# A change to a kernel

A Trainium2 kernel in raw Bass. Each change is traced through the code before it is run; then its result is given, and at the end why.

## The inputs

From the reference program:

~~~python
kernel_name = 'mk_adaln_ffn_d2_seqx_r4_3d198b'
~~~

The reference program's inputs, by name, type and shape:

~~~text
x: float32 [32, 64, 1024]
cond_128: float32 [32, 128]
fside_S_0: float32 [64]
L0_cond_W0: float32 [128, 128]
L0_cond_b0: float32 [128]
L0_cond_W1: float32 [128, 128]
L0_cond_b1: float32 [128]
L0_cond_W2: float32 [128, 8]
L0_cond_b2: float32 [8]
L0_cond_weight: float32 [8, 64, 64, 1]
L0_cond_bias_k: float32 [8, 64]
L0_ffn_weight: float32 [1024, 1024]
L0_ffn_bias: float32 [1024]
L0_ffn_gate_w: float32 [8, 1024]
L0_ffn_in_channel_scale: float32 [8, 1024]
L0_ffn_out_channel_scale: float32 [8, 1024]
L1_cond_weight: float32 [64, 16, 9]
L1_cond_c_weight: float32 [64, 128]
L1_ffn_W: float32 [1024, 1024]
L1_ffn_b: float32 [1024]
L1_ffn_Wq: float32 [256, 1024]
L1_ffn_Wk: float32 [256, 1024]
L1_ffn_A: float32 [8, 16, 1024]
L1_ffn_Bm: float32 [8, 1024, 16]
~~~

## The kernel

This version passes the check below. Parts that the changes do not touch are left out, as marked.

~~~python
from contextlib import ExitStack
import concourse.bass as bass
from concourse import mybir
F32 = mybir.dt.float32
F32R = mybir.dt.float32r
ALU = mybir.AluOpType
ACT = mybir.ActivationFunctionType
AX = mybir.AxisListType
P = 128
B, S, H = 32, 64, 1024
TILES = B * S // P
PAIRS = TILES // 2
L8 = H // P
HALF = 512
E = 8
K8 = 8
R = 16
DK = 32
GROUPS, CG, TAPS = 4, 16, 9
NBG = 2 * GROUPS
NB = P + 1
NQK = 2 * E * DK
NA = E * R
NH = (NQK + NA) // 2
NW = 2 * NH + HALF
EP = 32
C_W0, C_CT, C_B0, C_B1 = 0, 128, 160, 161
C_W1, C_W2, C_CW = 162, 290, 298
C_GATE, C_ID, C_SEL = 362, 618, 746
C_RLO, C_SLO, C_SSG = 754, 755, 756
C_END = 757
PRODUCTS = ((0, 0), (0, 1), (1, 0))
TURN_AT, BLOCK_AT, SUM_AT, CONV0_AT = 7, 18, 26, 8
SIGNS_FIRST = 4
LORA_AT = 11
R_B2, R_FS, R_BK = 0, 8, 72
R_HALF, R_TILE, R_END = 136, 264, 392
def adaln_ffn_kernel(nc, x, consts, rows, mix, wsign, scales, bias0, toep, wearly, wlate, bm, bias1, out):
    x1_dram = nc.dram_tensor("x1_scratch", (TILES * P, H), F32, kind="Internal").ap()
    rows_dram = nc.dram_tensor("token_rows_scratch", (2, B, S), F32, kind="Internal").ap()
    aggb_row = rows_dram[0:1].rearrange("a b s -> a (b s)")
    ctx_row = rows_dram[1:2].rearrange("a b s -> a (b s)")
    ctx = ExitStack()
    with ctx:
        def sb(name, shape, dt=F32):
            return ctx.enter_context(nc.sbuf_tensor(name, shape, dt))
        def sem(name):
            return ctx.enter_context(nc.semaphore(name))
        def sems(name):
            return [sem(f"{name}{p}") for p in range(2)]
        cst = sb("cst", [P, C_END])
        rws = sb("rws", [64, R_END])
        late = sb("late", [P, 2 * L8 * HALF], F32R)
        early = sb("early", [P, 2, L8, NW], F32R)
        lora = sb("lora", [P, 2, H], F32R)
        band = sb("band", [P, 2 * GROUPS, P])
        late_raw = sb("late_raw", [P, 2, H])
        stage = sb("stage", [P, 2, NW])
        scale_w = sb("scale_w", [P, HALF], F32R)
        parts = sb("parts", [P, 2, 2, L8, P], F32R)
        y_t = sb("y_t", [P, 2, L8, P])
        work = sb("work", [P, 3, H])
        xs = sb("xs", [P, 2, H])
        raw = sb("raw", [P, 2, NBG, NB])
        mix_w = sb("mix_w", [P, S, K8])
        weighted = sb("weighted", [P, S, K8])
        agg = sb("agg", [P, 2, S])
        att_bc = sb("att_bc", [P, TILES, K8])
        bias_bc = sb("bias_bc", [P, H])
        row_bc = sb("row_bc", [P, 2, P])
        routing = sb("routing", [P, P])
        routing_hi = sb("routing_hi", [P, P], F32R)
# ... lines 73 to 78 left out
        hid = sb("hid", [P, 2, B])
        att = sb("att", [B, 64])
        att_t = sb("att_t", [K8, B])
        tok_rows = sb("tok_rows", [B, 2, S])
        signs = late[:, :].rearrange("p (c n) -> p c n", c=L8)
        wlate_s = late[:, :].rearrange("p (a c n) -> p a c n", a=2, c=L8)
        z_t = y_t[:, 0, :, :]
        os_sb = work[:, 0, :]
        resid = work[:, 1:3, :]
        sign_src = [stage[:, 0, 0:H], stage[:, 1, 0:H], late_raw[:, 0, :], late_raw[:, 1, :], os_sb,
                    band[:, :, :].rearrange("p a n -> p (a n)"), resid[:, 0, :], resid[:, 1, :]]
        att_tiles = wh[0:B, :].rearrange("b (t k) -> b t k", t=TILES)
        att_rep = qk[0:K8, :, :].rearrange("k a n -> k (a n)").rearrange("k (b r) -> k b r", b=4)
        late_src = [late_raw[:, 0, :], late_raw[:, 1, :], stage[:, 1, 0:H], xs[:, 0, :]]
        ident = cst[:, C_ID:C_ID + P]
        bank = [ctx.enter_context(nc.psum_tensor(f"bank{k}", [P, HALF], F32)) for k in range(8)]
        consts_loaded = [sem(f"consts_loaded{k}") for k in range(3)]
        rows_loaded = sem("rows_loaded")
        mix_loaded = sem("mix_loaded")
        scales_loaded = sem("scales_loaded")
# ... lines 99 to 110 left out
        ctx_done = sem("ctx_done")
        att_step = sem("att_step")
        att_exp = sem("att_exp")
        att_turned = sem("att_turned")
        att_t_ready = sem("att_t_ready")
        aggb_done = sem("aggb_done")
        tok_rows_ready = sem("tok_rows_ready")
        att_rep_ready = sem("att_rep_ready")
        att_tiled = sem("att_tiled")
        att_spread = sem("att_spread")
        att_bc_ready = sem("att_bc_ready")
        first_rows_done = sem("first_rows_done")
        first_rows_ready = sem("first_rows_ready")
        sign_loaded = [sem(f"sign_loaded{c}") for c in range(L8)]
        signs_ready = sem("signs_ready")
        agg_weighted = sem("agg_weighted")
        agg_ready = sem("agg_ready")
# ... lines 128 to 181 left out
        def tile_rows(dram, t):
            return dram[bass.ds(t * P, P), :]
        @block.sync
        def _(sp):
            def load_x(i, p):
                sp.dma_start(xs[:, p, :], tile_rows(x, 2 * i + p)).then_inc(x_loaded[p], 16)
            def load_row(row, i, p, loaded):
                src = row[0:1, bass.ds((2 * i + p) * P, P)]
                sp.dma_start(row_bc[:, p, :], src.broadcast_to([P, P])).then_inc(loaded[p], 16)
            def load_stage(p, src, n):
                sp.dma_start(stage[:, p, 0:n], src).then_inc(stage_loaded[p], 16)
            def load_consts(k, lo, hi):
                sp.dma_start(cst[:, lo:hi], consts[:, lo:hi]).then_inc(consts_loaded[k], 16)
            def load_sign(c):
                sp.dma_start(sign_src[c], wsign[:, c, :]).then_inc(sign_loaded[c], 16)
            load_consts(0, C_W0, C_W1)
            sp.dma_start(rws[:, :], rows).then_inc(rows_loaded, 16)
            load_consts(2, C_GATE, C_END)
            load_x(0, 0)
            for c in range(3):
                load_sign(c)
            sp.dma_start(bias_bc[:, 0:HALF], scales).then_inc(scales_loaded, 16)
            load_sign(3)
            load_x(0, 1)
            for c in range(4, L8):
                load_sign(c)
            sp.wait_ge(tok_rows_ready, 2)
            sp.dma_start(rows_dram.rearrange("a b s -> b a s"), tok_rows[:, :, :]).then_inc(rows_stored, 16)
            def load_next(i, p, biased):
                sp.wait_ge(y_biased, biased)
                load_x(i, p)
                load_row(aggb_row, i, p, aggb_loaded)
            def load_again(i, p):
                sp.dma_start(resid[:, p, :], tile_rows(x, 2 * i + p)).then_inc(x_again_loaded[p], 16)
            sp.wait_ge(rows_stored, 16)
            load_next(1, 0, 2)
            for p in range(2):
                sp.wait_ge(signs_ready, 7 + p)
                load_again(0, p)
            sp.wait_ge(scale_ready, 1)
            sp.dma_start(bias_bc[:, :], bias0.broadcast_to([P, H])).then_inc(bias0_loaded, 16)
            load_next(1, 1, 4)
            late_pairs = wlate.rearrange("q (k c) n -> k q (c n)", c=2)
# ... lines 225 to 230 left out
            def store_x1(i, p):
                sp.wait_ge(x1_ready, 4 * i + 2 * p + 2)
                sp.dma_start(tile_rows(x1_dram, 2 * i + p), resid[:, p, :]).then_inc(x1_stored[p], 16)
            def replace_x1(i, p):
                store_x1(i, p)
                sp.wait_ge(x1_stored[p], 16 * (i + 1))
                load_again(i + 1, p)
            def next_chunk(i):
                sp.wait_ge(stage_hi[0], i + 1)
                sp.wait_ge(stage_lo[0], i + 1)
                load_stage(0, wearly[:, bass.ds(i + 1, 1), :].rearrange("p a n -> p (a n)"), NW)
# ... lines 242 to 254 left out
            sp.dma_start(stage[:, 1, 0:H], late_pairs[2]).then_inc(late_loaded[2], 16)
            sp.wait_ge(y_done, 2 * TILES - 2)
            sp.dma_start(xs[:, 0, :], late_pairs[3]).then_inc(late_loaded[3], 16)
            for p in range(2):
# ... lines 259 to 262 left out
            def load_raw(i, p):
                sp.wait_ge(x1_stored[p], 16 * (i + 1))
                src = tile_rows(x1_dram, 2 * i + p).rearrange("(n c) (l q) -> l c n q", c=CG, l=L8)
                half = L8 // 2
                for lo in range(2):
                    for l in range(half):
                        part = (lo * half + l) * CG
                        at = 1 - lo
                        sp.dma_start(raw[part:part + CG, p, :, at:at + P],
                                     src[(1 - lo) * half + l]).then_inc(raw_loaded[p], 16)
# ... lines 273 to 275 left out
            replace_x1(last - 1, 1)
            sp.wait_ge(xb_ready, 2 * TILES)
            sp.dma_start(bias_bc[:, :], bias1.broadcast_to([P, H])).then_inc(bias1_loaded, 16)
            store_x1(last, 0)
            store_x1(last, 1)
            def load_resid(i, p):
                sp.dma_start(resid[:, p, :], tile_rows(x1_dram, 2 * i + p)).then_inc(resid_loaded[p], 16)
# ... lines 283 to 285 left out
            def store_out(i, p, both):
                sp.wait_ge(out_ready, both)
                sp.dma_start(tile_rows(out, 2 * i + p), resid[:, p, :]).then_inc(out_stored[p], 16)
# ... lines 289 to 298 left out
            for h in range(2):
                sp.wait_ge(out_ready, 4 * last + 3 + h)
                cols = slice(h * HALF, (h + 1) * HALF)
                sp.dma_start(tile_rows(out, TILES - 1)[:, cols], resid[:, 1, cols]).then_inc(out_stored[1], 16)
            for p in range(2):
                sp.wait_ge(out_stored[p], 16 * (PAIRS + p))
        @block.tensor
        def _(pe):
            mm = nc.tensor.matmul
            pe.wait_ge(consts_loaded[0], 16)
            mm(bank[0][:, 0:B], cst[:, C_W0:C_W0 + P], cst[:, C_CT:C_CT + B], start=True, stop=True).then_inc(mlp_done, 1)
            pe.wait_ge(consts_loaded[1], 16)
            pe.wait_ge(mlp_act, 1)
            mm(bank[0][:, B:2 * B], cst[:, C_W1:C_W1 + P], hid[:, 0, :], start=True, stop=True).then_inc(mlp_done, 1)
            pe.wait_ge(mlp_act, 2)
            mm(bank[2][0:B, 0:K8], hid[:, 1, :], cst[:, C_W2:C_W2 + K8], start=True, stop=True).then_inc(mlp_done, 1)
            mm(bank[7][0:B, 0:S], cst[:, C_CT:C_CT + B], cst[:, C_CW:C_CW + S], start=True, stop=True).then_inc(ctx_done, 1)
            pe.wait_ge(consts_loaded[2], 16)
            pe.wait_ge(att_tiled, 1)
            mm(bank[2][:, 0:P], rws[0:B, R_HALF:R_HALF + P], wh[0:B, :], start=True, stop=True).then_inc(att_spread, 1)
            nc.tensor.transpose(bank[3][0:K8, 0:B], att[:, 32:32 + K8], ident[0:B, 0:B]).then_inc(att_turned, 1)
            bias_k = rws[0:K8, R_BK:R_BK + S]
            pe.wait_ge(att_t_ready, 1)
            mm(bank[5][0:B, 0:S], att_t[:, :], bias_k, start=True, stop=True).then_inc(aggb_done, 1)
            pe.wait_ge(att_rep_ready, 1)
            for b in range(4):
                last = mm(bank[4][:, b * S:(b + 1) * S], att_rep[:, b, :], bias_k, start=True, stop=True)
            last.then_inc(first_rows_done, 1)
            def inputs_of_y(i, p):
                pe.wait_ge(x_loaded[p], 16 * (i + 1))
                pe.wait_ge(agg_ready, 2 * i + p + 1)
            def product_y(i, p):
                for c in range(L8):
                    for b in range(2):
                        for g in range(2):
                            at = c * P + g * S
                            rows = slice(b * S, (b + 1) * S)
                            made = mm(bank[b][g * S:(g + 1) * S, c * S:(c + 1) * S], xs[rows, p, at:at + S],
                                      agg[rows, p, :], start=True, stop=True)
                        if c == L8 - 1:
                            made.then_inc(y_done, 1)
            def product_logits(i, p, first_tile=False):
                pe.wait_ge(y_biased, 4 * i + 2 * p + 2)
                if not first_tile:
                    pe.wait_ge(gate_exp, 2 * i + p)
                for c in range(L8):
                    at = slice(EP * (c % 4), EP * (c % 4) + EP)
                    made = mm(bank[2][at, 0:P], cst[:, C_GATE + c * EP:C_GATE + (c + 1) * EP], y_t[:, p, c, :],
                              start=(c < 4), stop=(c >= 4))
                made.then_inc(logits_made, 1)
            def sum_logits(i, p, first_tile=False):
                pe.wait_ge(logits_copied, 2 * i + p + 1)
                if not first_tile:
                    pe.wait_ge(u_ready, 4 * i + 2 * p - 1)
                mm(bank[2][:, 0:E], logits_t[:, :], cst[:, C_SEL:C_SEL + E], start=True, stop=True).then_inc(logits_done, 1)
            def turn_routing(i, p, first_tile=False):
                pe.wait_ge(routing_ready, 2 * i + p + 1)
                if not first_tile:
                    pe.wait_ge(u_ready, 4 * i + 2 * p)
                nc.tensor.transpose(bank[3][:, 0:P], routing[:, :], ident).then_inc(routing_turned, 1)
            def product_scales(i, p, first_tile=False, copied=1):
                pe.wait_ge(routing_split, 2 * i + p + 1)
                pe.wait_ge(logits_copied, 2 * i + p + copied)
                if not first_tile:
                    pe.wait_ge(out_scale_ready, 4 * i + 2 * p)
                for c in range(4):
                    for h in range(2):
                        rows = slice(32 * h, 32 * h + 32)
                        made = mm(bank[2 + h][:, c * P:(c + 1) * P], scale_w[rows, c * P:(c + 1) * P],
                                  routing_t[rows, :], start=True, stop=True)
                        if c == 3:
                            made.then_inc(in_scale_done, 1)
                    if c < 2:
                        rows = slice(64 + 32 * c, 96 + 32 * c)
                        mm(bank[6 + c][:, :], routing_t[rows, :], scale_w[rows, :], start=True,
                           stop=True).then_inc(out_scale_done, 1)
            def ffn0_step(i, p, k, first_tile=False):
                h, c, a = k // 16, k % 16 // 8 * 4 + k % 4, k % 8 // 4
                if k in (0, 8):
                    pe.wait_ge(u_hi, 4 * i + 2 * p + 1 + k // 8)
                if k in (4, 12):
                    pe.wait_ge(u_lo, 4 * i + 2 * p + 1 + k // 8)
                if k % 16 == 0 and not first_tile:
                    pe.wait_ge(scaled, 4 * i + 2 * p - 1 + h)
                if first_tile and h == 0 and a == 0:
                    pe.wait_ge(signs_ready, c + 1)
                last = mm(bank[4 + h][:, :], parts[:, p, a, c, :], signs[:, c, h * HALF:(h + 1) * HALF],
                          start=(k % 16 == 0), stop=(k % 16 == 15))
                if k % 16 == 15:
                    last.then_inc(ffn0_done, 1)
            inputs_of_y(0, 0)
            product_y(0, 0)
            inputs_of_y(0, 1)
            product_logits(0, 0, True)
            product_y(0, 1)
            sum_logits(0, 0, True)
            turn_routing(0, 0, True)
            pe.wait_ge(scale_ready, 1)
            product_scales(0, 0, True)
            def period0(i, p, one, two=None, three=None):
                for k in range(32):
                    if k == TURN_AT:
                        turn_routing(*one)
                    if k == BLOCK_AT:
                        if three:
                            inputs_of_y(*three)
                        if two:
                            product_logits(*two)
                        if three:
                            product_y(*three)
                        product_scales(*one, copied=2 if two else 1)
                    if k == SUM_AT and two:
                        sum_logits(*two)
                    ffn0_step(i, p, k)
            for k in range(32):
                if k == 6:
                    pe.wait_ge(u_ready, 1)
                    product_logits(0, 1)
                if k == 10:
                    inputs_of_y(1, 0)
                    sum_logits(0, 1)
                    product_y(1, 0)
                if k == 16:
                    turn_routing(0, 1)
                if k == 22:
                    inputs_of_y(1, 1)
                    product_logits(1, 0)
                    product_y(1, 1)
                    product_scales(0, 1, copied=2)
                if k == 28:
                    sum_logits(1, 0)
                ffn0_step(0, 0, k, True)
            period0(0, 1, (1, 0), (1, 1), (2, 0))
            with pe.Fori(1, PAIRS - 2) as i:
# ... lines 433 to 438 left out
            def inputs_of_conv(i, p):
                pe.wait_ge(raw_loaded[p], (i + 1) * (16 * L8))
            def product_conv(p, other):
                low, high = slice(0, S), slice(S, P)
                steps = ((low, 1, slice(0, P)), (high, 0, slice(0, P)), (low, 0, low), (high, 1, high))
                for n in range(NBG):
                    for k, (rows, s, cols) in enumerate(steps):
                        into = (bank[n // 4], bank[other + n // 4])[k % 2]
                        at = (n % 4) * P
                        for g in range(2):
                            last = mm(into[g * S:(g + 1) * S, at + cols.start:at + cols.stop],
                                      raw[rows, p, n, s + g * S:s + (g + 1) * S],
                                      band[rows, s * GROUPS + n % 4, cols], start=(k < 2), stop=(k >= 2))
                        if n % 4 == 3 and k >= 2:
                            last.then_inc(conv_done, 1)
            for k in range(32):
                if k == CONV0_AT:
                    pe.wait_ge(y_biased, 2 * TILES)
                    pe.wait_ge(band_loaded, 16)
                    pe.wait_ge(pads_zeroed, 2)
                    pe.wait_ge(u_ready, 2 * TILES)
                    inputs_of_conv(0, 0)
                    product_conv(0, 2)
                ffn0_step(last_i, 1, k)
            def z_step(dst, w, p, k, close=True):
                c, (a, b) = k // 3, PRODUCTS[k % 3]
                return mm(dst, parts[:, p, a, c, :], w(b, c), start=(k == 0), stop=(close and k == 23))
            def period1(i, p, ni, q, late_ready=None):
                pe.wait_ge(z_hi, 4 * i + 2 * p + 2)
                pe.wait_ge(z_lo, 4 * i + 2 * p + 2)
                for h in range(2):
                    for k in range(24):
                        if h == 1 and k == 12 and ni is not None:
                            inputs_of_conv(ni, q)
                            if late_ready:
                                pe.wait_ge(out_scale_ready, 2 * TILES)
                            else:
                                pe.wait_ge(out_ready, 4 * i + 2 * p)
# ... lines 477 to 480 left out
                if late_ready:
                    pe.wait_ge(scaled, 2 * TILES)
                o = [bank[4 + 2 * p], bank[5 + 2 * p]]
                for k in range(24):
# ... lines 485 to 490 left out
                def add_lora(h):
                    for k, (a, b) in enumerate(PRODUCTS):
                        last = mm(o[h][:, :], wh_t[:, a, :], lora[:, b, h * HALF:(h + 1) * HALF],
                                  start=False, stop=(k == 2))
                    last.then_inc(ffn1_done, 1)
# ... lines 496 to 506 left out
            pe.wait_ge(z_biased, 2)
            pe.wait_ge(u_ready, 2 * TILES)
            period1(0, 0, 0, 1, True)
            def gates(i, p):
                pe.wait_ge(qk_mult, 2 * i + p)
                pe.wait_ge(z_biased, 4 * i + 2 * p + 2)
            gates(0, 1)
            period1(0, 1, 1, 0)
            with pe.Fori(1, PAIRS - 1) as i:
                for p in range(2):
                    gates(i, p)
                    pe.wait_ge(out_ready, 4 * i + 2 * p - 2)
                    period1(i, p, i + p, 1 - p)
            gates(last_i, 0)
            pe.wait_ge(out_ready, 4 * last_i - 2)
            period1(last_i, 0, last_i, 1)
            gates(last_i, 1)
            pe.wait_ge(out_ready, 4 * last_i)
            period1(last_i, 1, None, None)
        @block.scalar
        def _(act):
            do = nc.scalar.activation
            act.dma_start(cst[:, C_W1:C_GATE], consts[:, C_W1:C_GATE]).then_inc(consts_loaded[1], 16)
            act.dma_start(mix_w[:, :, :], mix).then_inc(mix_loaded, 16)
            for k in range(2):
                act.wait_ge(mlp_done, k + 1)
                do(hid[:, k, :], bank[0][:, k * B:(k + 1) * B], ACT.Gelu,
                   bias=cst[:, C_B0 + k:C_B0 + k + 1]).then_inc(mlp_act, 1)
            act.wait_ge(att_step, 2)
            do(att[:, 16:16 + K8], att[:, 0:K8], ACT.Exp, bias=att[:, 8:9], accum_out=att[:, 9:10]).then_inc(att_exp, 1)
            act.wait_ge(att_turned, 1)
            do(att_t[:, :], bank[3][0:K8, 0:B], ACT.Copy).then_inc(att_t_ready, 1)
            do(att_rep[:, :, :], bank[3][0:K8, 0:4].rearrange("k (b a) -> k b a", a=1).broadcast_to([K8, 4, P]),
               ACT.Copy).then_inc(att_rep_ready, 1)
            act.wait_ge(first_rows_done, 1)
            do(row_bc[:, :, :].rearrange("p a n -> p (a n)"), bank[4][:, 0:2 * P], ACT.Copy).then_inc(first_rows_ready, 1)
            def take_signs(c):
                act.wait_ge(sign_loaded[c], 16)
                do(signs[:, c, :], sign_src[c], ACT.Sign).then_inc(signs_ready, 1)
            for c in range(SIGNS_FIRST - 1):
                take_signs(c)
            act.wait_ge(scales_loaded, 16)
            do(scale_w[:, :], bias_bc[:, 0:HALF], ACT.Copy, scale=cst[:, C_SSG:C_SSG + 1]).then_inc(scale_hi, 1)
            take_signs(SIGNS_FIRST - 1)
            def copy_logits(i, p):
                act.wait_ge(logits_made, 2 * i + p + 1)
                do(logits_t[:, :], bank[2][:, 0:P], ACT.Copy).then_inc(logits_copied, 1)
            def gate_exps(i, p):
                act.wait_ge(gate_max, 2 * i + p + 1)
                do(gate[:, 8:16], bank[2][:, 0:E], ACT.Exp, bias=gate[:, 0:1], accum_out=gate[:, 1:2]).then_inc(gate_exp, 1)
            def spread_routing(i, p):
                act.wait_ge(gate_rcp, 2 * i + p + 1)
                do(routing[:, :].rearrange("p (a e) -> p a e", e=E),
                   gate[:, 8:16].rearrange("p (a e) -> p a e", a=1).broadcast_to([P, P // E, E]), ACT.Copy,
                   scale=gate[:, 4:5]).then_inc(routing_ready, 1)
            def round_routing(i, p):
                act.wait_ge(routing_turned, 2 * i + p + 1)
                do(routing_hi[:, :], bank[3][:, 0:P], ACT.Copy).then_inc(routing_rounded, 1)
            def round_parts(i, p, src, ready, done, cols, halves=(0, 1)):
                for h in halves:
                    act.wait_ge(ready, 4 * i + 2 * p + h + 1)
                    do(cols(parts[:, p, 0], h), cols(src, h), ACT.Copy).then_inc(done, 1)
            by_block = lambda a, h: a[:, 4 * h:4 * h + 4, :]
            by_token = lambda a, h: a[:, :, 64 * h:64 * h + 64]
            def copy_out_scale(i, p, h, reused=True):
                act.wait_ge(out_scale_done, 4 * i + 2 * p + h + 1)
                if reused:
                    act.wait_ge(x1_ready, 4 * i + 2 * p - 1 + h)
                do(os_sb[:, h * HALF:(h + 1) * HALF], bank[6 + h][:, :], ACT.Copy).then_inc(out_scale_ready, 1)
            def round_stage(p, n, loaded, dst):
                act.wait_ge(stage_loaded[p], loaded)
                do(dst, stage[:, p, 0:n], ACT.Copy).then_inc(stage_hi[p], 1)
            def round_u(i, p, fresh=False):
                if not fresh:
                    act.wait_ge(ffn0_done, 4 * i + 2 * p - 2)
                round_parts(i, p, y_t[:, p], u_ready, u_hi, by_block)
            copy_logits(0, 0)
            take_signs(SIGNS_FIRST)
            gate_exps(0, 0)
            spread_routing(0, 0)
            take_signs(SIGNS_FIRST + 1)
            round_routing(0, 0)
            take_signs(SIGNS_FIRST + 2)
            act.wait_ge(signs_ready, SIGNS_FIRST + 3)
            round_u(0, 0, True)
            take_signs(SIGNS_FIRST + 3)
            copy_out_scale(0, 0, 0, False)
            copy_out_scale(0, 0, 1, False)
            copy_logits(0, 1)
            gate_exps(0, 1)
            spread_routing(0, 1)
            act.wait_ge(signs_ready, L8)
            round_routing(0, 1)
            copy_logits(1, 0)
            round_u(0, 1, True)
            gate_exps(1, 0)
            spread_routing(1, 0)
            copy_out_scale(0, 1, 0)
            round_stage(1, H, 16, lora[:, 0, :])
            def period0(i, p, one, two=None, chunk=None):
                if one:
# ... lines 608 to 620 left out
            period0(0, 1, (1, 0), (1, 1), 0)
            with act.Fori(1, PAIRS - 1) as i:
                period0(i, 0, (i, 1), (i + 1, 0))
                period0(i, 1, (i + 1, 0), (i + 1, 1), i)
            last = PAIRS - 1
            period0(last, 0, (last, 1))
            period0(last, 1, None, None, last)
            act.wait_ge(ffn0_done, 2 * TILES - 2)
            round_parts(0, 0, z_t, z_biased, z_hi, by_token)
            act.wait_ge(ffn0_done, 2 * TILES)
            for k in range(4):
                act.wait_ge(late_loaded[k], 16)
                do(wlate_s[:, 0, 2 * k:2 * k + 2, :].rearrange("p c n -> p (c n)"), late_src[k],
                   ACT.Copy).then_inc(late_hi, 1)
            def period1(i, p, ni, q):
                nq, n0 = NQK // 2, NH - NQK // 2
                act.wait_ge(qk_done, 4 * i + 2 * p + 1)
                do(qk[:, 0, 0:n0], bank[2][:, nq:NH], ACT.Copy).then_inc(k_copied, 1)
                act.wait_ge(qk_done, 4 * i + 2 * p + 2)
                do(qk[:, 0, n0:nq], bank[3][:, 0:nq - n0], ACT.Copy).then_inc(k_copied, 1)
                act.wait_ge(score_max, 4 * i + 2 * p + 2)
                do(gate[:, 16:24], gate[:, 24:32], ACT.Exp, bias=gate[:, 2:3], scale=float(DK) ** -0.5,
                   accum_out=gate[:, 3:4]).then_inc(score_exp, 1)
                if ni is not None:
                    round_parts(ni, q, z_t, z_biased, z_hi, by_token, (0,))
                act.wait_ge(wh_turned, 2 * i + p + 1)
                do(wh_t[:, 0, :], bank[3][:, NH:NH + P], ACT.Copy).then_inc(wh_hi, 1)
                if ni is not None:
                    round_parts(ni, q, z_t, z_biased, z_hi, by_token, (1,))
            with act.Fori(0, PAIRS - 1) as i:
                period1(i, 0, i, 1)
                period1(i, 1, i + 1, 0)
            last = PAIRS - 1
            period1(last, 0, last, 1)
            period1(last, 1, None, None)
        @block.vector
        def _(dve):
            v = nc.vector
            v.memset(raw[0:64, :, :, 0:1], 0.0).then_inc(pads_zeroed, 1)
            v.memset(raw[64:128, :, :, P:NB], 0.0).then_inc(pads_zeroed, 1)
            dve.wait_ge(rows_loaded, 16)
            dve.wait_ge(mlp_done, 3)
            v.tensor_tensor(att[:, 0:K8], bank[2][0:B, 0:K8], rws[0:B, R_B2:R_B2 + K8], ALU.add).then_inc(att_step, 1)
            dve.wait_ge(att_step, 1)
            v.tensor_reduce(att[:, 8:9], att[:, 0:K8], AX.X, ALU.max, negate=True).then_inc(att_step, 1)
            dve.wait_ge(att_exp, 1)
            v.reciprocal(att[:, 10:11], att[:, 9:10]).then_inc(att_step, 1)
            dve.wait_ge(att_step, 3)
            v.tensor_scalar(att[:, 32:32 + K8], att[:, 16:16 + K8], att[:, 10:11], None, ALU.mult).then_inc(att_step, 1)
            dve.wait_ge(att_step, 4)
            v.tensor_tensor(att_tiles, att[:, 32:32 + K8].rearrange("b (t k) -> b t k", t=1).broadcast_to([B, TILES, K8]),
                            rws[0:B, R_TILE:R_TILE + P].rearrange("b (t k) -> b t k", t=TILES), ALU.mult).then_inc(att_tiled, 1)
            dve.wait_ge(att_spread, 1)
            v.tensor_copy(att_bc[:, :, :].rearrange("p t k -> p (t k)"), bank[2][:, 0:P]).then_inc(att_bc_ready, 1)
            def mix_kernels(i, p, first_tile=False):
                t = 2 * i + p
                if not first_tile:
                    dve.wait_ge(agg_ready, t)
                v.tensor_tensor(weighted[:, :, :], mix_w[:, :, :], att_bc[:, bass.ds(t, 1), :].broadcast_to([P, S, K8]),
                                ALU.mult).then_inc(agg_weighted, 1)
                dve.wait_ge(agg_weighted, t + 1)
                v.tensor_reduce(agg[:, p, :], weighted[:, :, :], AX.X, ALU.add).then_inc(agg_ready, 1)
            dve.wait_ge(mix_loaded, 16)
            dve.wait_ge(att_bc_ready, 1)
            mix_kernels(0, 0, True)
            dve.wait_ge(ctx_done, 1)
            v.tensor_tensor(tok_rows[:, 1, :], bank[7][0:B, 0:S], rws[0:B, R_FS:R_FS + S], ALU.add).then_inc(tok_rows_ready, 1)
            dve.wait_ge(aggb_done, 1)
            v.tensor_copy(tok_rows[:, 0, :], bank[5][0:B, 0:S]).then_inc(tok_rows_ready, 1)
            def add_mix_bias(i, p, first_tiles=False):
                if first_tiles:
                    dve.wait_ge(first_rows_ready, 1)
                else:
                    dve.wait_ge(aggb_loaded[p], 16 * i)
                    dve.wait_ge(u_lo, 4 * i + 2 * p - 2)
                for b in range(2):
                    dve.wait_ge(y_done, 4 * i + 2 * p + b + 1)
                    tokens = slice(b * S, (b + 1) * S)
                    v.tensor_tensor(y_t[:, p, :, tokens], bank[b][:, :].rearrange("p (c t) -> p c t", c=L8),
                                    row_bc[:, p:p + 1, tokens].broadcast_to([P, L8, S]), ALU.add).then_inc(y_biased, 1)
            def route_max(i, p):
                dve.wait_ge(logits_done, 2 * i + p + 1)
                v.tensor_reduce(gate[:, 0:1], bank[2][:, 0:E], AX.X, ALU.max, negate=True).then_inc(gate_max, 1)
            def route_sum(i, p):
                dve.wait_ge(gate_exp, 2 * i + p + 1)
                v.reciprocal(gate[:, 4:5], gate[:, 1:2]).then_inc(gate_rcp, 1)
            def split_routing(i, p):
                dve.wait_ge(routing_rounded, 2 * i + p + 1)
                v.scalar_tensor_tensor(routing_t[:, :], routing_hi[:, :].bitcast(F32), cst[:, C_RLO:C_RLO + 1],
                                       bank[3][:, 0:P], ALU.mult, ALU.add).then_inc(routing_split, 1)
            def scale_in(i, p):
                for h in range(2):
                    dve.wait_ge(in_scale_done, 4 * i + 2 * p + h + 1)
                    y_h = y_t[:, p, 4 * h:4 * h + 4, :]
                    v.tensor_tensor(y_h, bank[2 + h][:, :].rearrange("p (c t) -> p c t", c=4), y_h,
                                    ALU.mult).then_inc(u_ready, 1)
            def take_rest(i, p, src, rounded, done, cols, halves=(0, 1)):
                for h in halves:
                    dve.wait_ge(rounded, 4 * i + 2 * p + h + 1)
                    v.tensor_tensor(cols(parts[:, p, 1], h), cols(src, h), cols(parts[:, p, 0], h).bitcast(F32),
                                    ALU.subtract).then_inc(done, 1)
            def scale_out(i, p, h):
                dve.wait_ge(ffn0_done, 4 * i + 2 * p + h + 1)
                dve.wait_ge(out_scale_ready, 4 * i + 2 * p + h + 1)
                o = os_sb[:, h * HALF:(h + 1) * HALF]
                v.tensor_tensor(o, bank[4 + h][:, :], o, ALU.mult).then_inc(scaled, 1)
            by_block = lambda a, h: a[:, 4 * h:4 * h + 4, :]
            by_token = lambda a, h: a[:, :, 64 * h:64 * h + 64]
            def rest_of_u(i, p, h):
                take_rest(i, p, y_t[:, p], u_hi, u_lo, by_block, (h,))
            add_mix_bias(0, 0, True)
            dve.wait_ge(scale_hi, 1)
            v.scalar_tensor_tensor(scale_w[:, :], bias_bc[:, 0:HALF], cst[:, C_SLO:C_SLO + 1], scale_w[:, :].bitcast(F32),
                                   ALU.mult, ALU.add).then_inc(scale_ready, 1)
            mix_kernels(0, 1)
            route_max(0, 0)
            route_sum(0, 0)
            split_routing(0, 0)
            scale_in(0, 0)
            rest_of_u(0, 0, 0)
            add_mix_bias(0, 1, True)
            rest_of_u(0, 0, 1)
            mix_kernels(1, 0)
            route_max(0, 1)
            route_sum(0, 1)
            mix_kernels(1, 1)
            add_mix_bias(1, 0)
            split_routing(0, 1)
            scale_out(0, 0, 0)
            scale_in(0, 1)
# ... lines 751 to 754 left out
            add_mix_bias(1, 1)
            mix_kernels(2, 0)
            def period0(i, p, before, one, two=None, three=None, four=None):
                scale_out(*before, 1)
                split_routing(*one)
                if four:
                    mix_kernels(*four)
                scale_out(i, p, 0)
                scale_in(*one)
# ... lines 764 to 780 left out
            def add_context(i, p, other, halves=(0, 1)):
                dve.wait_ge(ctx_loaded[p], 16 * (i + 1))
                dve.wait_ge(z_lo, 4 * i + 2 * p)
                by_group = lambda made: made[:, :].rearrange("p (n l c) -> p n l c", n=4, l=L8)
                for h in halves:
                    zt = z_t[:, :, 64 * h:64 * h + 64].rearrange("p l (n c) -> p n l c", c=CG)
                    add = row_bc[:, p:p + 1, 64 * h:64 * h + 64].rearrange("p l (n c) -> p n l c", c=CG)
                    dve.wait_ge(conv_done, 8 * i + 4 * p + 2 * h + 1)
                    v.tensor_tensor(zt, by_group(bank[h]), add.broadcast_to([P, 4, L8, CG]),
                                    ALU.add).then_inc(conv_halved, 1)
                    dve.wait_ge(conv_done, 8 * i + 4 * p + 2 * h + 2)
                    dve.wait_ge(conv_halved, 4 * i + 2 * p + h + 1)
                    v.tensor_tensor(zt, by_group(bank[other + h]), zt, ALU.add).then_inc(z_biased, 1)
            dve.wait_ge(u_lo, 2 * TILES)
            add_context(0, 0, 2)
            take_rest(0, 0, z_t, z_hi, z_lo, by_token)
            scale_out(last, 1, 0)
            scale_out(last, 1, 1)
            def rest_of_late(k):
                dve.wait_ge(late_hi, k + 1)
                cols = slice(2 * k, 2 * k + 2)
                hi, lo = (wlate_s[:, a, cols, :].rearrange("p c n -> p (c n)") for a in range(2))
                v.tensor_tensor(lo, late_src[k], hi.bitcast(F32), ALU.subtract).then_inc(late_lo, 1)
            rest_of_late(1)
            rest_of_late(3)
            def period1(i, p, ni, q):
                t1 = 2 * i + p + 1
                dve.wait_ge(k_copied, 2 * t1)
                v.tensor_tensor(qk[:, 1, :], bank[2][:, 0:NQK // 2], qk[:, 0, :], ALU.mult).then_inc(qk_mult, 1)
                dve.wait_ge(qk_mult, t1)
                v.tensor_reduce(gate[:, 24:32], qk[:, 1, :].rearrange("p (e d) -> p e d", e=E), AX.X,
                                ALU.add).then_inc(scores_ready, 1)
                dve.wait_ge(scores_ready, t1)
                v.tensor_reduce(gate[:, 5:6], gate[:, 24:32], AX.X, ALU.max, negate=True).then_inc(score_max, 1)
                dve.wait_ge(score_max, 2 * t1 - 1)
                v.tensor_scalar(gate[:, 2:3], gate[:, 5:6], float(DK) ** -0.5, None, ALU.mult).then_inc(score_max, 1)
                dve.wait_ge(score_exp, t1)
                v.reciprocal(gate[:, 6:7], gate[:, 3:4]).then_inc(score_rcp, 1)
                dve.wait_ge(score_rcp, t1)
                w = gate[:, 16:24].rearrange("p (e a) -> p e a", a=1).broadcast_to([P, E, R])
                v.scalar_tensor_tensor(wh[:, :].rearrange("p (e r) -> p e r", e=E), w, gate[:, 6:7],
                                       bank[3][:, NH - NA:NH].rearrange("p (e r) -> p e r", e=E),
                                       ALU.mult, ALU.mult).then_inc(wh_ready, 1)
                if ni is not None:
                    add_context(ni, q, 4 + 2 * q, (0,))
# ... lines 826 to 843 left out
        def _(pool):
            g = nc.gpsimd
            def add_bias0(i, p):
                pool.wait_ge(x_again_loaded[p], 16 * (i + 1))
                g.tensor_tensor(resid[:, p, :], resid[:, p, :], bias_bc[:, :], ALU.add).then_inc(xb_ready, 2)
            def make_x1(i, p, h):
                pool.wait_ge(xb_ready, 4 * i + 2 * p + 2)
                pool.wait_ge(scaled, 4 * i + 2 * p + h + 1)
                cols = slice(h * HALF, (h + 1) * HALF)
                g.tensor_tensor(resid[:, p, cols], os_sb[:, cols], resid[:, p, cols], ALU.add).then_inc(x1_ready, 1)
            def rest_of_stage(p, n, rounded, dst, hi):
                pool.wait_ge(stage_hi[p], rounded)
                g.tensor_tensor(dst, stage[:, p, 0:n], hi.bitcast(F32), ALU.subtract).then_inc(stage_lo[p], 1)
            def period0(before, now, chunk=None):
                make_x1(*before, 1)
                add_bias0(*now)
                if chunk is not None:
                    hi, lo = (early[:, a, bass.ds(chunk, 1), :].rearrange("p a n -> p (a n)") for a in range(2))
                    rest_of_stage(0, NW, chunk + 1, lo, hi)
                make_x1(*now, 0)
            pool.wait_ge(u_lo, 2)
            pool.wait_ge(bias0_loaded, 16)
            add_bias0(0, 0)
            make_x1(0, 0, 0)
            period0((0, 0), (0, 1), 0)
            rest_of_stage(1, H, 1, lora[:, 1, :], lora[:, 0, :])
            with pool.Fori(1, PAIRS) as i:
                period0((i - 1, 1), (i, 0))
                period0((i, 0), (i, 1), i)
            last = PAIRS - 1
            make_x1(last, 1, 1)
            for k in (0, 2):
                pool.wait_ge(late_hi, k + 1)
                hi, lo = (wlate_s[:, a, 2 * k:2 * k + 2, :].rearrange("p c n -> p (c n)") for a in range(2))
                g.tensor_tensor(lo, late_src[k], hi.bitcast(F32), ALU.subtract).then_inc(late_lo, 1)
            pool.wait_ge(bias1_loaded, 16)
            def add_bias1(i, p):
                pool.wait_ge(resid_loaded[p], 16 * (i + 1))
                g.tensor_tensor(resid[:, p, :], resid[:, p, :], bias_bc[:, :], ALU.add).then_inc(resid_ready, 1)
            with pool.Fori(0, PAIRS - 1) as i:
                for p in range(2):
                    add_bias1(i, p)
            add_bias1(last, 0)
            add_bias1(last, 1)
_INS = ["x", "consts", "rows", "mix", "wsign", "scales", "bias0", "toep", "wearly", "wlate", "bm", "bias1"]
def lay_out(a):
# ... lines 890 to 895 left out
    consts = z(P, C_END)
# ... lines 897 to 906 left out
    rows = z(64, R_END)
# ... lines 908 to 916 left out
    mix = np.tile(f["L0_cond_weight"].reshape(K8, S, S).transpose(2, 1, 0), (2, 1, 1))
    scales = np.concatenate([np.tile(perm(f[name], 1)[:, h * HALF:(h + 1) * HALF], (4, 1))
# ... lines 919 to 934 left out
def kernel(**inputs):
# ... lines 936 to 941 left out
    for name in _INS:
        a = np.ascontiguousarray(given[name])
        arrays[f"in_{name}"] = a
        args.append(nc.dram_tensor(f"in_{name}", a.shape, mybir.dt.from_np(a.dtype), kind="ExternalInput").ap())
    out = nc.dram_tensor("out_tokens", (TILES * P, H), F32, kind="ExternalOutput").ap()
# ... lines 947 to 951 left out
~~~

## The check

Each version is built for the chip and then run in the instruction-level simulator with its race detector on. The run must end, and the outputs must be finite and agree with the reference within bounds. A version can fail by a data race, a semaphore race, a deadlock, NaN or inf, wrong values, a read of memory that it has not written, or a refusal by the build. The simulator fills memory that was never written with NaN and refuses most reads of bytes that still belong to an earlier tile. The race detector takes semaphore waits and drains, with what follows from them, as order. Queue order serves between TensorE's matmuls and transposes, except in the row-tile case below; on another engine it does not order a compute instruction's write after an earlier compute instruction's read, whatever the distance. It also counts as data races, when nothing orders them, two engines on one PSUM bank and 32-partition quadrant, reads included; two matmuls from different row tiles of one tiling mode into one bank and quadrant; and two Pool instructions in which different Q7 cores both read or both write the same 16 partitions, the cores being counted from each operand's start partition. A wait on an engine's compute instruction covers its earlier compute instructions. Most reads of SBUF or PSUM bytes last written under another tensor's name are refused, padding included.

## Change 1, to the kernel above

~~~diff
--- before.py
+++ after.py
@@ -31,7 +31,6 @@
 C_END = 757
 PRODUCTS = ((0, 0), (0, 1), (1, 0))
 TURN_AT, BLOCK_AT, SUM_AT, CONV0_AT = 7, 18, 26, 8
-SIGNS_FIRST = 4
 LORA_AT = 11
 R_B2, R_FS, R_BK = 0, 8, 72
 R_HALF, R_TILE, R_END = 136, 264, 392
@@ -195,13 +194,14 @@
             def load_sign(c):
                 sp.dma_start(sign_src[c], wsign[:, c, :]).then_inc(sign_loaded[c], 16)
             load_consts(0, C_W0, C_W1)
-            sp.dma_start(rws[:, :], rows).then_inc(rows_loaded, 16)
+            load_consts(1, C_W1, C_GATE)
             load_consts(2, C_GATE, C_END)
             load_x(0, 0)
-            for c in range(3):
+            for c in range(2):
                 load_sign(c)
             sp.dma_start(bias_bc[:, 0:HALF], scales).then_inc(scales_loaded, 16)
-            load_sign(3)
+            for c in range(2, 4):
+                load_sign(c)
             load_x(0, 1)
             for c in range(4, L8):
                 load_sign(c)
@@ -316,14 +316,17 @@
             pe.wait_ge(consts_loaded[2], 16)
             pe.wait_ge(att_tiled, 1)
             mm(bank[2][:, 0:P], rws[0:B, R_HALF:R_HALF + P], wh[0:B, :], start=True, stop=True).then_inc(att_spread, 1)
+            pe.wait_ge(att_step, 4)
             nc.tensor.transpose(bank[3][0:K8, 0:B], att[:, 32:32 + K8], ident[0:B, 0:B]).then_inc(att_turned, 1)
             bias_k = rws[0:K8, R_BK:R_BK + S]
+            def first_rows(p):
+                pe.wait_ge(att_rep_ready, p + 1)
+                for b in range(2 * p, 2 * p + 2):
+                    last = mm(bank[4 + 2 * p][:, b * S:(b + 1) * S], att_rep[:, b, :], bias_k, start=True, stop=True)
+                last.then_inc(first_rows_done, 1)
+            first_rows(0)
             pe.wait_ge(att_t_ready, 1)
             mm(bank[5][0:B, 0:S], att_t[:, :], bias_k, start=True, stop=True).then_inc(aggb_done, 1)
-            pe.wait_ge(att_rep_ready, 1)
-            for b in range(4):
-                last = mm(bank[4][:, b * S:(b + 1) * S], att_rep[:, b, :], bias_k, start=True, stop=True)
-            last.then_inc(first_rows_done, 1)
             def inputs_of_y(i, p):
                 pe.wait_ge(x_loaded[p], 16 * (i + 1))
                 pe.wait_ge(agg_ready, 2 * i + p + 1)
@@ -388,10 +391,11 @@
                     last.then_inc(ffn0_done, 1)
             inputs_of_y(0, 0)
             product_y(0, 0)
+            first_rows(1)
+            product_logits(0, 0, True)
+            sum_logits(0, 0, True)
             inputs_of_y(0, 1)
-            product_logits(0, 0, True)
             product_y(0, 1)
-            sum_logits(0, 0, True)
             turn_routing(0, 0, True)
             pe.wait_ge(scale_ready, 1)
             product_scales(0, 0, True)
@@ -526,7 +530,7 @@
         @block.scalar
         def _(act):
             do = nc.scalar.activation
-            act.dma_start(cst[:, C_W1:C_GATE], consts[:, C_W1:C_GATE]).then_inc(consts_loaded[1], 16)
+            act.dma_start(rws[:, :], rows).then_inc(rows_loaded, 16)
             act.dma_start(mix_w[:, :, :], mix).then_inc(mix_loaded, 16)
             for k in range(2):
                 act.wait_ge(mlp_done, k + 1)
@@ -535,19 +539,25 @@
             act.wait_ge(att_step, 2)
             do(att[:, 16:16 + K8], att[:, 0:K8], ACT.Exp, bias=att[:, 8:9], accum_out=att[:, 9:10]).then_inc(att_exp, 1)
             act.wait_ge(att_turned, 1)
+            def repeat_first(p):
+                pair = bank[3][0:K8, 2 * p:2 * p + 2].rearrange("k (b a) -> k b a", a=1)
+                do(att_rep[:, 2 * p:2 * p + 2, :], pair.broadcast_to([K8, 2, P]), ACT.Copy).then_inc(att_rep_ready, 1)
+            def copy_first(p):
+                act.wait_ge(first_rows_done, p + 1)
+                do(row_bc[:, p, :], bank[4 + 2 * p][:, p * P:(p + 1) * P], ACT.Copy).then_inc(first_rows_ready, 1)
+            repeat_first(0)
             do(att_t[:, :], bank[3][0:K8, 0:B], ACT.Copy).then_inc(att_t_ready, 1)
-            do(att_rep[:, :, :], bank[3][0:K8, 0:4].rearrange("k (b a) -> k b a", a=1).broadcast_to([K8, 4, P]),
-               ACT.Copy).then_inc(att_rep_ready, 1)
-            act.wait_ge(first_rows_done, 1)
-            do(row_bc[:, :, :].rearrange("p a n -> p (a n)"), bank[4][:, 0:2 * P], ACT.Copy).then_inc(first_rows_ready, 1)
+            repeat_first(1)
+            copy_first(0)
             def take_signs(c):
                 act.wait_ge(sign_loaded[c], 16)
                 do(signs[:, c, :], sign_src[c], ACT.Sign).then_inc(signs_ready, 1)
-            for c in range(SIGNS_FIRST - 1):
+            for c in range(2):
                 take_signs(c)
             act.wait_ge(scales_loaded, 16)
             do(scale_w[:, :], bias_bc[:, 0:HALF], ACT.Copy, scale=cst[:, C_SSG:C_SSG + 1]).then_inc(scale_hi, 1)
-            take_signs(SIGNS_FIRST - 1)
+            copy_first(1)
+            take_signs(2)
             def copy_logits(i, p):
                 act.wait_ge(logits_made, 2 * i + p + 1)
                 do(logits_t[:, :], bank[2][:, 0:P], ACT.Copy).then_inc(logits_copied, 1)
@@ -581,15 +591,15 @@
                     act.wait_ge(ffn0_done, 4 * i + 2 * p - 2)
                 round_parts(i, p, y_t[:, p], u_ready, u_hi, by_block)
             copy_logits(0, 0)
-            take_signs(SIGNS_FIRST)
             gate_exps(0, 0)
             spread_routing(0, 0)
-            take_signs(SIGNS_FIRST + 1)
             round_routing(0, 0)
-            take_signs(SIGNS_FIRST + 2)
-            act.wait_ge(signs_ready, SIGNS_FIRST + 3)
+            take_signs(3)
+            take_signs(4)
+            act.wait_ge(signs_ready, 5)
             round_u(0, 0, True)
-            take_signs(SIGNS_FIRST + 3)
+            for c in range(5, L8):
+                take_signs(c)
             copy_out_scale(0, 0, 0, False)
             copy_out_scale(0, 0, 1, False)
             copy_logits(0, 1)
@@ -666,10 +676,10 @@
             dve.wait_ge(att_exp, 1)
             v.reciprocal(att[:, 10:11], att[:, 9:10]).then_inc(att_step, 1)
             dve.wait_ge(att_step, 3)
+            v.scalar_tensor_tensor(att_tiles, att[:, 16:16 + K8].rearrange("b (t k) -> b t k", t=1).broadcast_to([B, TILES, K8]),
+                                   att[:, 10:11], rws[0:B, R_TILE:R_TILE + P].rearrange("b (t k) -> b t k", t=TILES),
+                                   ALU.mult, ALU.mult).then_inc(att_tiled, 1)
             v.tensor_scalar(att[:, 32:32 + K8], att[:, 16:16 + K8], att[:, 10:11], None, ALU.mult).then_inc(att_step, 1)
-            dve.wait_ge(att_step, 4)
-            v.tensor_tensor(att_tiles, att[:, 32:32 + K8].rearrange("b (t k) -> b t k", t=1).broadcast_to([B, TILES, K8]),
-                            rws[0:B, R_TILE:R_TILE + P].rearrange("b (t k) -> b t k", t=TILES), ALU.mult).then_inc(att_tiled, 1)
             dve.wait_ge(att_spread, 1)
             v.tensor_copy(att_bc[:, :, :].rearrange("p t k -> p (t k)"), bank[2][:, 0:P]).then_inc(att_bc_ready, 1)
             def mix_kernels(i, p, first_tile=False):
@@ -685,11 +695,12 @@
             mix_kernels(0, 0, True)
             dve.wait_ge(ctx_done, 1)
             v.tensor_tensor(tok_rows[:, 1, :], bank[7][0:B, 0:S], rws[0:B, R_FS:R_FS + S], ALU.add).then_inc(tok_rows_ready, 1)
+            mix_kernels(0, 1)
             dve.wait_ge(aggb_done, 1)
             v.tensor_copy(tok_rows[:, 0, :], bank[5][0:B, 0:S]).then_inc(tok_rows_ready, 1)
             def add_mix_bias(i, p, first_tiles=False):
                 if first_tiles:
-                    dve.wait_ge(first_rows_ready, 1)
+                    dve.wait_ge(first_rows_ready, p + 1)
                 else:
                     dve.wait_ge(aggb_loaded[p], 16 * i)
                     dve.wait_ge(u_lo, 4 * i + 2 * p - 2)
@@ -732,7 +743,6 @@
             dve.wait_ge(scale_hi, 1)
             v.scalar_tensor_tensor(scale_w[:, :], bias_bc[:, 0:HALF], cst[:, C_SLO:C_SLO + 1], scale_w[:, :].bitcast(F32),
                                    ALU.mult, ALU.add).then_inc(scale_ready, 1)
-            mix_kernels(0, 1)
             route_max(0, 0)
             route_sum(0, 0)
             split_routing(0, 0)
~~~

### Trace

1. Hunks in order.
 - `SIGNS_FIRST` is removed.
 - Sync: `rws` load replaced by `load_consts(1, C_W1, C_GATE)`; sign loads regrouped 2 / scales / 2 / x(0,1) / 4.
 - PE: `pe.wait_ge(att_step, 4)` added before the transpose; `first_rows(p)` writes bank 4 cols 0:128 (p=0) and bank 6 cols 128:256 (p=1), `first_rows_done` +1 each.
 - PE: `first_rows(1)`, `product_logits(0,0)`, `sum_logits(0,0)` placed before `inputs_of_y(0,1)`.
 - ACT: issues the `rws` load; `repeat_first`, `copy_first` split `att_rep` and `row_bc`; signs reordered.
 - DVE: `att_tiles` made by `scalar_tensor_tensor` from `att[:,16:24]`, `att[:,10:11]`; `mix_kernels(0,1)` moved earlier; `first_rows_ready` waits p+1.

2. Constants. `load_consts(1, C_W1, C_GATE)` increments `consts_loaded[1]` by 16, as the ACT line did: same columns 162:362, disjoint from 0:162 and 362:757. `rows_loaded` is raised by one DMA only, now on ACT. PE reads `rws[0:B, R_HALF...]` after `att_tiled` 1, whose producer follows DVE's `rows_loaded` wait. PE reads `bias_k` later still. DVE's first `rws` read follows that wait. Closed by `dve.wait_ge(rows_loaded, 16)`.

3. Leftover uses of `SIGNS_FIRST`. Printed uses in the scalar block are all replaced: two in the first loop, five afterwards. Left-out ACT lines 608 to 620 lie inside `period0`, where no sign step is expected; not guessed at.

4. Attention chain. DVE `att_step`: add 1, max 2, reciprocal 3, `tensor_scalar` 4. ACT's exp writes `att[:,16:24]` and `att[:,9:10]` and raises `att_exp`; DVE waits for it. The new `scalar_tensor_tensor` follows `dve.wait_ge(att_step, 3)`, so `att[:,10:11]` is finished. Shapes: in0 [32,16,8] by broadcast, in1 [32,16,8], scalar [32,1], output `att_tiles` [32,16,8] over `wh[0:B,:]`. Operands are all SBUF at partition 0, so one quadrant. `wh` is [P,128] in its view, 16·8 = 128. The `scalar_tensor_tensor` with a broadcast in0 and the same ops already occurs in period1's `wh` line. Legal.
 The following `tensor_scalar` writes `att[:,32:40]`, disjoint from `att[:,16:24]`, 10 and from `wh`. No hazard.
 The removed wait `att_step` 4 on DVE protected the read of `att[:,32:40]`, which DVE no longer reads. PE's transpose reads `att[:,32:40]`, and `att_tiled` no longer covers it; the new `pe.wait_ge(att_step, 4)` does.

5. Does the PE product to bank 2 collide? `mm(bank[2][:,0:P])` follows `att_tiled`; the earlier DVE read of `bank[2][0:B,0:K8]` was the `att_step` 1 instruction, earlier on DVE, covered. DVE's `tensor_copy` of bank 2 follows `att_spread`; the transpose goes to bank 3, a different bank.

6. `repeat_first(0)` on ACT reads `bank[3][0:K8, 0:2]`, writes `att_rep[:,0:2,:]`, that is part of `qk[0:K8]`; 4·128 = 512 = 2·256, and `qk` has NQK/2 = 256 columns per half, consistent. `att_rep_ready` 1. `att_t` 1, then `repeat_first(1)` sets `att_rep_ready` 2. All ACT reads of bank 3 follow `att_turned`. When is bank 3 next written? `turn_routing(0,0)` by PE, after `routing_ready` 1, an ACT increment from an instruction later in the ACT stream, which covers them.

7. PE `first_rows(0)`: waits `att_rep_ready` 1, b = 0, 1 into bank 4 columns 0:64, 64:128. lhsT `att_rep[:, b, :]` [8,128], rhs `bias_k` [8,64]; output [128,64]. Legal. `first_rows_done` 1. `copy_first(0)` reads bank 4 columns 0:128 into `row_bc[:,0,:]`: match.
 `first_rows(1)`: b = 2, 3, bank 6 columns 128:256. `copy_first(1)` reads `bank[6][:, 128:256]`: match. Each product has start and stop, so the bits of bank 6 are cleared and overwritten; nothing is read unwritten.
 Is bank 6 in use by others? The next writer is `product_scales(0,0)`: c = 0 writes `bank[6]`, PE. Must be after ACT's `copy_first(1)` read. PE waits `routing_split` 1 → DVE after `routing_rounded` 1 → ACT `round_routing(0,0)`, later than `copy_first(1)` on ACT. Closed. Bank 4's next writer is `ffn0_step(0,0,0)`, after `u_hi` 1, later on ACT than `copy_first(0)`. Closed.

8. Is there a semaphore race on `first_rows_done` or `first_rows_ready`? Each has one incrementing engine, PE and ACT respectively, in order; the waits are 1 and 2. `att_rep_ready` likewise is ACT only. `att_t` wait follows `first_rows(0)` on PE, harmless.

9. `row_bc` readers. DVE `add_mix_bias(0,0)` waits `first_rows_ready` 1 and reads `row_bc[:,0]`; ACT's later `copy_first(1)` writes `row_bc[:,1]`, disjoint. `add_mix_bias(0,1)` waits 2. Then the SP reload: `load_next(1,0,2)` writes `row_bc[:,0]` after `y_biased` 2, which are the two adds of tile 0. `load_next(1,1,4)` writes `row_bc[:,1]` after `y_biased` 4, which follows `first_rows_ready` 2. Write after write is ordered through DVE. Closed.

10. Deadlock around the split. PE order: `first_rows(0)`, wait `att_t_ready`, aggb product, `product_y(0,0)` (x(0,0), `agg_ready` 1), `first_rows(1)` (`att_rep_ready` 2, reached early), `product_logits(0,0)` (`y_biased` 2), `sum_logits` (`logits_copied` 1), `inputs_of_y(0,1)` (`agg_ready` 2), `product_y(0,1)`, `turn_routing`.
 ACT: copy_first(0), signs 0, 1, scale copy, `copy_first(1)` needs `first_rows_done` 2, hence `product_y(0,0)`, which needs `agg_ready` 1 and x(0,0) only. Then sign 2, `copy_logits(0,0)` needs `logits_made` 1, needs `y_biased` 2: DVE.
 DVE: mix(0,0), context row (`ctx_done`), mix(0,1), aggb copy (`aggb_done` 1), `add_mix_bias(0,0)` (`first_rows_ready` 1, `y_done` 1, 2), `scale_hi` 1, scale_w, `route_max(0,0)` (`logits_done` 1). No circle.
 SP: everything before `tok_rows_ready` 2 has no waits, so x, scales and signs arrive.

11. `product_y(0,1)` writes banks 0 and 1, previously read by `add_mix_bias(0,0)`. `product_logits(0,0)` waits `y_biased` 2 earlier on PE, so both reads are done. In the former order the same wait also preceded it. Bank 0 first use: ACT Gelu reads `bank[0]` columns before `mlp_act` 2, which PE waited on.

12. Bank 2 around logits. `product_logits` writes bank 2 on PE after `y_biased` 2; DVE's copy of bank 2 (`att_bc_ready`) precedes on DVE. `sum_logits` overwrites after `logits_copied` 1. `route_max` reads after `logits_done` 1, `gate_exps` after `gate_max` 1. Next bank 2 writer is `product_scales(0,0)`, after `routing_split` 1, downstream of both. Nothing touches bank 2 from `product_y(0,1)`.
 Logits for c < 4 start at four different column quadrants; accumulation c ≥ 4 is unchanged.

13. `mix_kernels(0,1)` moved: t = 1 waits `agg_ready` 1 before writing `weighted`, then `agg_weighted` 2, writes `agg[:,1,:]`. Read by `product_y(0,1)` after `agg_ready` 2. Next `mix_kernels(1,0)` waits `agg_ready` 2 and rewrites `agg[:,0]`; its PE reader `product_y(0,0)` is long done, through `y_biased`. `mix_kernels(1,1)` rewrites `agg[:,1]` after `add_mix_bias(0,1)`, which waited `y_done` 4. Sound.

14. Signs. Stages: c = 0, 1 `stage`, 2, 3 `late_raw`, 4 `os_sb`, 5 `band`, 6, 7 `resid`. The DMAs to them have one semaphore each. `os_sb` is overwritten by `copy_out_scale(0,0,0)` on ACT after signs 4; the printed wait `act.wait_ge(signs_ready, 5)` covers sign 4's read, as queue order alone would not order the write after it. Formerly the wait was 7. Do other reuses depend on that 7? SP's `load_again(0,p)` waits `signs_ready` 7 + p itself: `resid[:,0]` is sign 6, raised seventh; order 0..7 holds. `stage` 1 and `late_raw` reloads are in left-out lines 225 to 230; signs 0 to 3 still come first, and the count semantics c+1 are unchanged.
 PE `ffn0_step` waits `signs_ready` c + 1 for c = 0..7: in order, fine. `signs_ready` 8 does not depend on `ffn0`: ACT issues 5 to 7 after `round_u(0,0,True)`, which needs `u_ready` 2, from `scale_in`, before any ffn0 step.

15. The scale copy. `scale_w` is written by ACT, then DVE after `scale_hi`. Was `scale_hi` 1 gating something else? `bias_bc` reload waits `scale_ready` 1; unchanged. `cst[:, C_SSG]` is in consts 2; ACT reads it with no direct wait on `consts_loaded[2]`. PE waits it before the `att_spread` product, and the transpose's `att_turned`, awaited by ACT, follows it. Closed by `act.wait_ge(att_turned, 1)`. `C_B0`, `C_B1` (160, 161) lie in consts 0, awaited by PE before `mlp_done`.

16. DVE `split_routing(0,0)` reads `C_RLO` in consts 2, behind PE. `rest_of_u(0,0,0)`, then `add_mix_bias(0,1)`: needs `y_done` 4, which PE issues before `turn_routing(0,0)`, thus earlier. No stall. `parts` and ACT's `round_u` use `u_ready` from DVE; unaffected. `routing`, `logits_t` first uses are unchanged.
 `product_scales(0,0)` writes banks 2, 3, 6, 7. Bank 3: DVE `split_routing` read, raised `routing_split`. Bank 7: tok_rows read, earlier on DVE than `routing_split`. Bank 5: DVE aggb copy precedes `u_ready`, hence `u_hi`, hence ffn0. All ordered.

17. `copy_first(1)` and the `att_rep` alias: `qk` is next written in period1, far behind. The ACT output [8,2,128] from a PSUM broadcast read is the former form with 2 for 4. `att_t` and `att_rep` are plain F32 like before.

18. Weighing: the riskiest new access is bank 6 of `first_rows(1)` against `product_scales`' first write, closed by `pe.wait_ge(routing_split, 2 * i + p + 1)` through `routing_rounded`. The second is the transpose's read of `att[:,32:40]`, closed by `pe.wait_ge(att_step, 4)`. The left-out lines carry a small residual risk. No printed line shows a fault, so the forecast is that the version passes.

Verdict before the run: it passes the check (chance of passing: 88 in 100).

### Result

The version passed the check. It also gave the right result on a Trainium2 chip.

## Why change 1 passed

A near version failed with a data race:

~~~text
PsumBankConflict: PSUM bank conflict (core 0): PE WRITE(bank4) and the earlier Activation READ(bank4) both use PSUM bank 4, partitions 0-31, and nothing orders them: the earlier instruction is Activation instruction #9 and engine PE is only synchronized with Activation instructions through #8.
Prior Instruction I-2411 : ACT Activation wait:S[first_rows_done]>=1 out=[dt.float32@row_bc_set:[[256, 128], [1, 128]]] in=[dt.float32@bank4_set:[[512, 128], [1, 128]], 0, 1, 0] func=ActivationFunctionType.Copy  update:S[first_rows_ready]++1
[cut]
~~~

From that version to this one:

~~~diff
--- before.py
+++ after.py
@@ -323,5 +323,5 @@
                 pe.wait_ge(att_rep_ready, p + 1)
                 for b in range(2 * p, 2 * p + 2):
-                    last = mm(bank[4][:, b * S:(b + 1) * S], att_rep[:, b, :], bias_k, start=True, stop=True)
+                    last = mm(bank[4 + 2 * p][:, b * S:(b + 1) * S], att_rep[:, b, :], bias_k, start=True, stop=True)
                 last.then_inc(first_rows_done, 1)
             first_rows(0)
@@ -545,5 +545,5 @@
             def copy_first(p):
                 act.wait_ge(first_rows_done, p + 1)
-                do(row_bc[:, p, :], bank[4][:, p * P:(p + 1) * P], ACT.Copy).then_inc(first_rows_ready, 1)
+                do(row_bc[:, p, :], bank[4 + 2 * p][:, p * P:(p + 1) * P], ACT.Copy).then_inc(first_rows_ready, 1)
             repeat_first(0)
             do(att_t[:, :], bank[3][0:K8, 0:B], ACT.Copy).then_inc(att_t_ready, 1)
~~~

The place most easily broken is the split of the first token rows. `first_rows(1)` now runs right after `product_y(0, 0)`, and its only wait of its own is `pe.wait_ge(att_rep_ready, p + 1)`, value 2. `repeat_first(1)` raises that, and on ACT it stands before `copy_first(0)`. `product_y(0, 0)` needs only `x_loaded` and `agg_ready`. The wait on `y_biased` 2, which would cover `copy_first(0)` through `first_rows_ready`, comes afterwards in `product_logits(0, 0, True)`. So nothing orders `first_rows(1)` after `copy_first(0)`'s read.

What keeps it right is `bank[4 + 2 * p]`: the second pair goes to bank 6 while ACT reads bank 4. The near version had `bank[4]` in both lines. Its message names a PE write against Activation instruction #9, whose printed wait `first_rows_done` >= 1 and 128-column read make it `copy_first(0)`. PE was synchronized only through #8, likely `repeat_first(1)`; the PE write is likely `first_rows(1)`. Columns 0:128 and 128:256 are disjoint, but the rule, from the stated check and the Trainium skill's PSUM page, goes by bank and quadrant.

Bank 6 is next written by `product_scales(0, 0, True)`, after `routing_split` 1. That follows `routing_rounded`, raised on ACT after `copy_first(1)`.

The trace in hindsight. Step 7 decided it: it places the pairs in banks 4 and 6, gives `ffn0_step` as the next writer of bank 4, and orders `product_scales` after `copy_first(1)`. It did not say that `first_rows(1)` itself is unordered against `copy_first(0)`, which the near version's message shows.

One reason is false. Step 13 says the PE reader is "long done, through `y_biased`". DVE raises `y_biased` itself; what tells it that `product_y(0, 0)` finished is its wait in `add_mix_bias(0, 0, True)` for `y_done` 1 and 2. Step 3 also miscounts: of the two uses of `SIGNS_FIRST` that it puts in the first loop, one is the loop's bound and the other stands after the scale copy.

Step 14 rested on left-out lines 225 to 230 for the `stage` and `late_raw` reloads, and step 3 left lines 608 to 620 open, expecting no sign step there. The pass settles both for the check, and the reported chip run gave the right result.

To carry over. When one PSUM product and its evacuation are split into two rounds, check whether the second matmul waits on the first copy, directly or through another engine; disjoint columns do not separate PE and ACT inside one bank and quadrant, so without that order the rounds need different banks or quadrants.
